# A change to a kernel

A Trainium2 kernel in raw Bass. Each change is traced through the code before it is run; then its result is given, and at the end why.

## The inputs

From the reference program:

~~~python
kernel_name = 'mk_seq_preln_d1_jaxref_r2_aa6592'
_drawn_inputs = setup_inputs
def setup_inputs(seed: int=0):
    np.random.seed(seed)
    _w = jnp.asarray
    def _L0_attn_setup():
        import jax, jax.numpy as jnp
        import numpy as np
        BATCH, SEQ, D_MODEL = (4, 1024, 512)
        D_STATE, D_CONV = (16, 4)
        def _silu(u):
            return u * jax.nn.sigmoid(u)
        key = jax.random.key(seed)
        ks = jax.random.split(key, 6)
        s = 0.02
        x = jax.random.normal(ks[0], (BATCH, SEQ, D_MODEL), jnp.float32)
        in_proj_w = jax.random.normal(ks[1], (2 * D_MODEL, D_MODEL), jnp.float32) * s
        conv_w = jax.random.normal(ks[2], (D_MODEL, D_CONV), jnp.float32) * s
        conv_b = jax.random.normal(ks[3], (D_MODEL,), jnp.float32) * s
        x_proj_w = jax.random.normal(ks[4], (2 * D_STATE + 1, D_MODEL), jnp.float32) * s
        A_log = jnp.log(jnp.broadcast_to(jnp.arange(1, D_STATE + 1, dtype=jnp.float32), (D_MODEL, D_STATE)))
        D_param = jnp.ones((D_MODEL,), jnp.float32)
        out_proj_w = jax.random.normal(ks[5], (D_MODEL, D_MODEL), jnp.float32) * s
        return {'x': x, 'in_proj_w': in_proj_w, 'conv_w': conv_w, 'conv_b': conv_b, 'x_proj_w': x_proj_w, 'A_log': A_log, 'D_param': D_param, 'out_proj_w': out_proj_w}
    _L0_attn_in = _L0_attn_setup()
    def _L0_ffn_setup():
        import jax, jax.numpy as jnp
        import numpy as np
        TOP_K = 2
        EPS = 1e-10
        key = jax.random.key(seed)
        k1, k2, k3, k4 = jax.random.split(key, 4)
        B, S, H, E = (4, 1024, 512, 8)
        tokens = jax.random.normal(k1, (B, S, H), dtype=jnp.float32)
        router_w = jax.random.normal(k2, (E, H), dtype=jnp.float32) * (1.0 / np.sqrt(H))
        router_b = jax.random.normal(k3, (E,), dtype=jnp.float32) * 0.01
        expert_weights = jax.random.normal(k4, (E, H, H), dtype=jnp.float32) * (1.0 / np.sqrt(H))
        return {'tokens': tokens, 'router_w': router_w, 'router_b': router_b, 'expert_weights': expert_weights}
    _L0_ffn_in = _L0_ffn_setup()
    _d = {'L0_attn_x': _L0_attn_in['x'], 'L0_attn_in_proj_w': _L0_attn_in['in_proj_w'], 'L0_attn_conv_w': _L0_attn_in['conv_w'], 'L0_attn_conv_b': _L0_attn_in['conv_b'], 'L0_attn_x_proj_w': _L0_attn_in['x_proj_w'], 'L0_attn_A_log': _L0_attn_in['A_log'], 'L0_attn_D_param': _L0_attn_in['D_param'], 'L0_attn_out_proj_w': _L0_attn_in['out_proj_w'], 'L0_ffn_router_w': _L0_ffn_in['router_w'], 'L0_ffn_router_b': _L0_ffn_in['router_b'], 'L0_ffn_expert_weights': _L0_ffn_in['expert_weights']}
    _x0 = _d['L0_attn_x']
    _d['L0_attn_x'] = jax.random.normal(jax.random.fold_in(jax.random.key(seed), 1), (8, 1024, 512), dtype=_x0.dtype)
    del _x0
    return _d
def setup_inputs(seed=0):
    import zlib
    import numpy as np
    out = dict(_drawn_inputs(seed))
    spreads = {'L0_attn_D_param': (1.0, 0.6)}
    factors = {'L0_attn_in_proj_w': 2.886,
     'L0_attn_conv_w': 3.533,
     'L0_attn_conv_b': 3.38,
     'L0_attn_x_proj_w': 8.0,
     'L0_attn_A_log': 8.0,
     'L0_attn_out_proj_w': 2.727}
    for name, (base, spread) in spreads.items():
        noise = np.random.default_rng([zlib.crc32(name.encode()), seed]).standard_normal(out[name].shape)
        drawn = base * np.exp(spread * noise) if base else spread * noise
        out[name] = jnp.asarray(drawn.astype(out[name].dtype))
    for name, factor in factors.items():
        out[name] = (out[name] * factor).astype(out[name].dtype)
    return out
~~~

## The kernel

This version passes the check below. Parts that the changes do not touch are left out, as marked.

~~~python
import concourse.bass as bass
from concourse import mybir
from contextlib import ExitStack
def mamba_moe_kernel(nc, x, in_w, conv_w, conv_b, xp_w, a_log, d_param, out_w,
                     router_w, router_b, expert_w, out):
    fp32 = mybir.dt.float32
    u32 = mybir.dt.uint32
    i32 = mybir.dt.int32
    AX = mybir.AxisListType
    ALU = mybir.AluOpType
    ACT = mybir.ActivationFunctionType
    P = 128
    TOKENS, D = x.shape
    SEQ = 1024
    T = 512
    Q = T // P
    C = D // P
    N = a_log.shape[1]
    TAPS = conv_w.shape[1]
    E = expert_w.shape[0]
    BLOCKS = TOKENS // T
    BATCHES = TOKENS // SEQ
    LN_EPS = 1e-5
    EPS = 1e-10
    ROWS = 2
    UR = 4
    M = 2 * C
    TOP = 2
    SQ = SEQ // P
    CAP = SEQ
    XT = TOP * SQ + E
    HALF_XT = XT // 2
    REGION = E * CAP
    RESULTS = XT * P
    prep = {n: [] for n in range(N)}
    post = {n: [] for n in range(N)}
    prep[3] += [("load_x", 0), ("load_x", 1)]
    prep[5] += [("norm_stat", 0), ("norm_rstd", 0), ("norm_stat", 1), ("norm_rstd", 1),
                ("norm_apply", 0), ("norm_apply", 1), ("norm_T", 0), ("norm_T", 1), ("load_x", 2), ("load_x", 3),
                ("norm_evict", 0), ("norm_evict", 1)]
    prep[6] += [("norm_stat", 2), ("norm_rstd", 2), ("norm_stat", 3), ("norm_rstd", 3),
                ("norm_apply", 2), ("norm_apply", 3), ("norm_T", 2), ("norm_T", 3),
                ("norm_evict", 2), ("norm_evict", 3), ("conv_edge", 0)]
    for m, (n, later) in enumerate([(6, 7), (7, 7), (7, 8), (8, 8), (8, 9), (9, 10), (9, 10), (10, 11)]):
        prep[n].append(("project", m))
        prep[later].append(("project_evict", m))
        if m < C:
            prep[later].append(("conv", m))
    prep[11] += [("silu", 0)]
    prep[12] += [("dt_project", 0), ("b_project", 0)]
    prep[13] += [("dt_exp", 0), ("dt_plus", 0), ("b_scale", 0), ("b_store", 0),
                 ("c_project", 0), ("c_project", 1)]
    prep[14] += [("c_evict", 0), ("c_evict", 1)]
    post[0] += [("load_res", 0), ("load_res", 1),
                ("y_T", 0), ("y_T", 1), ("y_skip", 0), ("y_skip", 1), ("y_T", 2), ("y_T", 3),
                ("y_gate", 0), ("y_gate", 1), ("y_skip", 2), ("y_skip", 3), ("y_gate", 2), ("y_gate", 3)]
    route = [[("residual", q), ("rstd2", q), ("norm2", q), ("norm2_T", q), ("norm2_evict", q), ("router", q),
              ("gate_logits", q), ("gate_exp", q), ("gate_top", q), ("gate_weights", q), ("rank", q),
              ("row_of", q), ("scatter", q)] for q in range(Q)]
    post[1] += [("out_project", 0)] + route[0][:2] + [("store_x1", 0), ("out_project", 1)] + route[0][2:5]
    post[2] += route[1][:2] + [("store_x1", 1), ("load_res", 2)] + route[0][5:10] + route[0][10:]
    post[3] += [("out_project", 2)] + route[1][2:6] + [("load_res", 3)] + route[2][:2] + [("store_x1", 2)] + route[1][6:10]
    post[4] += route[1][10:] + [("out_project", 3)] + route[2][2:6] + route[3][:2] + [("store_x1", 3)]
    post[5] += route[2][6:]
    post[6] += route[3][2:8]
    post[7] += route[3][8:]
    xpert = {n: [] for n in range(N)}
    where = [0, 0, 3, 6, 7, 8, 9, 11, 12, 13, 14, 15]
    assert len(where) == HALF_XT and not XT % 2
    for i, n in enumerate(where):
        if i == 0:
            xpert[n] += [("rows_load", 0), ("rows_T", 0), ("rows_evict", 0), ("rows_load", 1)]
        if i + 1 < HALF_XT:
            xpert[n] += [("rows_T", i + 1), ("rows_evict", i + 1)]
        if i + 2 < HALF_XT:
            xpert[n] += [("rows_load", i + 2)]
        xpert[n] += [("expert", i), ("expert_evict", i), ("rows_store", i)]
    comb = {n: [] for n in range(N)}
    for q in range(Q):
        comb[3 * q + 1] += [("fetch", q), ("gather", q, 0)]
        comb[3 * q + 2] += [("add_row", q, 0), ("gather", q, 1)]
        comb[3 * q + 3] += [("add_row", q, 1), ("store", q)]
    def spread(lists, parts):
        n = len(lists)
        return [lists[n * i // parts:n * (i + 1) // parts] for i in range(parts)]
    def iteration(j, half):
        def on(first, last):
            return not isinstance(j, int) or first <= j <= last
        scan, tail = on(0, BLOCKS - 1), on(1, BLOCKS)
        do_prep, do_post = on(-1, BLOCKS - 2), on(1, BLOCKS)
        do_xpert, do_comb = on(3, BLOCKS + 2), on(5, BLOCKS + 4)
        steps = []
        if half == 1 and on(3, BLOCKS + 3):
            steps += [("slots_age", 0)]
        if half == 1 and on(1, BLOCKS + 1):
            steps += [("new_sequence", 0)]
        for n in range(N):
            side = [x for x, do in ((comb[n], do_comb), (post[n], do_post), (prep[n], do_prep), (xpert[n], do_xpert)) if do]
            side = [spread(x, C) for x in side]
            m, blk = (N - 1, -1) if n == 0 else (n - 1, 0)
            summing = tail if n == 0 else scan
            if summing:
                steps += [("h_T", m, 0, blk), ("h_T", m, 1, blk)]
            if scan and n + 1 < N:
                steps.append(("load_b", n + 1, 0))
            elif do_prep and n + 1 == N:
                steps.append(("load_b", 0, 1))
            for c in range(C):
                if scan:
                    steps += [("decay", n, c), ("u", n, c), ("scan", n, c)]
                if summing:
                    steps.append(("h_sum", m, c, blk))
                    if c + 2 < Q:
                        steps.append(("h_T", m, c + 2, blk))
                if n:
                    for x in side:
                        steps += x[c]
            if n == 0:
                for x in side:
                    steps += sum(x, [])
            if scan:
                steps.append(("keep_h", n))
        return steps
    WORK = 4
    TAKES = {"norm_T": "norm_evict", "project": "project_evict", "dt_project": "dt_plus", "b_project": "b_scale",
             "c_project": "c_evict", "y_T": "y_skip", "out_project": "residual", "norm2_T": "norm2_evict",
             "router": "gate_logits", "rank": "row_of", "rows_T": "rows_evict", "expert": "expert_evict"}
    LOOP_FROM = 7
    def takes(j):
        out, freed = [], set()
        for s in iteration(j, j % 2):
            if s[0] in TAKES:
                if len(out) >= WORK:
                    old = out[-WORK]
                    assert (TAKES[old[0]], old[1]) in freed, (s, old)
                out.append(s)
            freed.add(s[:2])
        return {s: k for k, s in enumerate(out)}
    ORDINAL = {j: takes(j) for j in range(-1, max(BLOCKS + 5, LOOP_FROM + 2))}
    FIRST_USE = {j: sum(len(ORDINAL[i]) for i in range(-1, j)) for j in ORDINAL}
    LOOP_USES = len(ORDINAL[LOOP_FROM]) if BLOCKS > LOOP_FROM + 1 else WORK
    assert LOOP_USES % WORK == 0
    def use_of(j, half, key):
        if isinstance(j, int):
            k = FIRST_USE[j] + ORDINAL[j][key]
            return k % WORK, k // WORK
        at = LOOP_FROM if half == 1 else LOOP_FROM + 1
        k = FIRST_USE[at] + ORDINAL[at][key]
        return k % WORK, (j - at) * (LOOP_USES // WORK) + k // WORK
    ctx = ExitStack()
    with ctx:
        def sb(name, shape, dt=fp32):
            return ctx.enter_context(nc.sbuf_tensor(name, shape, dt))
        def sem(name):
            return ctx.enter_context(nc.semaphore(name))
# ... lines 156 to 164 left out
        neg_a = sb("neg_a", [P, C, N])
        ident = sb("ident", [P, P])
        earlier = sb("earlier", [P, P])
        ones = sb("ones", [P, P])
        lane = sb("lane", [P, E])
        tile_no = sb("tile_no", [1, XT])
        minus_half = sb("minus_half", [P, 1])
# ... lines 172 to 191 left out
        x1 = sb("x1", [P, 2, D])
        stat2 = sb("stat2", [P, Q, 6])
        mv2 = sb("mv2", [P, Q, 2])
        veps2 = sb("veps2", [P, Q])
        rstd2 = sb("rstd2", [P, Q])
        xn2 = sb("xn2", [P, D])
        xn2T = sb("xn2T", [P, C, P])
        logit = sb("logit", [P, E])
        top_logit = sb("top_logit", [P, 8])
# ... lines 201 to 207 left out
        pick = sb("pick", [P, SQ, TOP, E])
        mask = sb("mask", [P, E])
        mask_sum = sb("mask_sum", [P, E])
# ... lines 211 to 220 left out
        tiles_f = sb("tiles_f", [P, E])
        tiles_to = sb("tiles_to", [P, E])
        shift = sb("shift", [P, E])
        token_shift = sb("token_shift", [P, SQ, TOP, E])
        result_f = sb("result_f", [P, SQ, TOP])
        past = sb("past", [1, XT, E])
        expert_f = sb("expert_f", [1, XT])
        before_f = sb("before_f", [1, XT])
        row_f = sb("row_f", [1, XT])
# ... lines 230 to 233 left out
        ye = sb("ye", [P, D])
        x_out = sb("x_out", [P, D])
        y_row = sb("y_row", [P, D])
        def bank(name):
            return ctx.enter_context(nc.psum_tensor(name, [P, 512], fp32))
        decay_bank = [bank(f"decay{i}") for i in range(2)]
        hT_bank = [bank(f"hT{i}") for i in range(2)]
        work_bank = [bank(f"work{i}") for i in range(WORK)]
        b_dram = nc.dram_tensor("b_scratch", [2, N, T], fp32, kind="Internal").ap()
        x1_dram = nc.dram_tensor("x1_scratch", [TOKENS, D], fp32, kind="Internal").ap()
        row_dram = nc.dram_tensor("row_scratch", [2 * REGION, D], fp32, kind="Internal").ap()
        res_dram = nc.dram_tensor("result_scratch", [2 * RESULTS, D], fp32, kind="Internal").ap()
# ... lines 246 to 272 left out
        summed = sem("summed")
        y_gated = sem("y_gated")
        res_loaded = [sem(f"res_loaded{i}") for i in range(2)]
        x1_stored = [sem(f"x1_stored{i}") for i in range(2)]
        stat2_half = sem("stat2_half")
        stat2_ready = sem("stat2_ready")
        veps2_ready = sem("veps2_ready")
        rstd2_ready = sem("rstd2_ready")
        xn2_ready = sem("xn2_ready")
# ... lines 282 to 289 left out
        row_step = sem("row_step")
        row_summed = sem("row_summed")
        rows_ready = sem("rows_ready")
        scattered = sem("scattered")
        aged = sem("aged")
        flipped = sem("flipped")
        table_step = sem("table_step")
# ... lines 297 to 302 left out
        GATE_STEPS, WEIGHT_STEPS, TABLE_STEPS, AGE_STEPS = 5, 9, 19, 3
        WEIGHT_LOADS = 9
        ZERO_LOADS = 9
        def wait(eng, s, value):
            if not isinstance(value, int) or value > 0:
                eng.wait_ge(s, value)
        def hold(eng, s, value):
            wait(eng, s, value)
            eng.nop(nofuse=True)
        def wait_full(eng, j, half, key):
            bank_no, before = use_of(j, half, key)
            eng.wait_ge(work_full[bank_no], before + 1)
            return work_bank[bank_no], work_free[bank_no]
        def wait_product(eng, j, half, key, ps=None):
            bank_no, before = use_of(j, half, key)
            if work_bank[bank_no] is not ps:
                eng.wait_ge(work_full[bank_no], before + 1)
        def wait_used(eng, j, half, key, ps=None):
            bank_no, before = use_of(j, half, key)
            if work_bank[bank_no] is not ps:
                eng.wait_ge(work_free[bank_no], before + 1)
        def run(eng, steps_of):
            looped = max(BLOCKS - LOOP_FROM - 1, 0) // 2
            for j in range(-1, LOOP_FROM):
                steps_of(j, j % 2, j // 2, iteration(j, j % 2))
            if looped:
                with eng.Fori(0, looped) as b:
                    odd, even = 2 * b + LOOP_FROM, 2 * b + LOOP_FROM + 1
                    steps_of(odd, 1, b + LOOP_FROM // 2, iteration(odd, 1))
                    steps_of(even, 0, b + LOOP_FROM // 2 + 1, iteration(even, 0))
            for j in range(LOOP_FROM + 2 * looped, BLOCKS + 5):
                steps_of(j, j % 2, j // 2, iteration(j, j % 2))
        block = ctx.enter_context(nc.Block())
        @block.sync
        def _(sync):
# ... lines 338 to 346 left out
            def steps_of(j, half, pair, steps):
                p, r = j + 1, j - 1
                for s in steps:
                    if s[0] == "load_x":
# ... lines 351 to 354 left out
                        elif not isinstance(j, int) or j >= 0:
                            bank_no, before = use_of(j - 1, 1 - half, ("norm_T", q + 2))
                            hold(sync, work_full[bank_no], before + 1)
                        sync.dma_start(xn[:, q % 2, :], x[bass.ds(p * T + q * P, P), :]).then_inc(x_loaded[q % 2], 16)
                    elif s[0] == "load_res":
                        q = s[1]
                        hold(sync, x1_stored[q % 2], 16 * (2 * r + q // 2))
                        if q >= 2:
                            hold(sync, xn2_ready, r * Q + q - 1)
                        sync.dma_start(x1[:, q % 2, :], x[bass.ds(r * T + q * P, P), :]).then_inc(res_loaded[q % 2], 16)
                    elif s[0] == "store_x1":
                        q = s[1]
                        bank_no, before = use_of(j, half, ("out_project", q))
                        hold(sync, work_free[bank_no], before + 1)
                        sync.dma_start(x1_dram[bass.ds(r * T + q * P, P), :], x1[:, q % 2, :]).then_inc(x1_stored[q % 2], 16)
                    elif s[0] == "b_store":
                        bank_no, before = use_of(j, half, ("b_project", 0))
                        hold(sync, work_free[bank_no], before + 1)
                        sync.dma_start(b_dram[1 - half].rearrange("n (a b) -> n a b", a=2), b_rows).then_inc(b_stored, 16)
                    elif s[0] == "load_b":
                        n, of = s[1], j + s[2]
                        hold(sync, b_stored, 16 * (of + 1))
                        hold(sync, u_ready, (of * N + n - ROWS + 1) * C)
                        sync.dma_start(b_ring[:, n % ROWS, :], b_dram[(half + s[2]) % 2, n:n + 1, :].to_broadcast([P, T])).then_inc(b_loaded[n % ROWS], 16)
                    elif s[0] == "rows_load":
                        i = s[1]
                        if i == 0:
                            hold(sync, table_step, (pair - 1 + half) * TABLE_STEPS)
                            hold(sync, scattered, 16 * TOP * SQ * (pair - 1 + half))
                            if isinstance(j, int) and j == 3:
                                sync.wait_ge(rows_zeroed, 16 * ZERO_LOADS)
                        if i == 0 and (not isinstance(j, int) or j > 3):
# ... lines 387 to 392 left out
                        row = sync.value_load(tile_row[0:1, at:at + 1], min_val=0, max_val=2 * REGION - P)
                        sync.dma_start(xe[:], row_dram[bass.ds(row, P), :]).then_inc(rows_loaded, 16)
                    elif s[0] == "rows_store":
                        i = s[1]
# ... lines 397 to 417 left out
        def _(pool):
# ... lines 419 to 440 left out
            def steps_of(j, half, pair, steps):
                p, r = j + 1, j - 1
                for s in steps:
# ... lines 444 to 489 left out
                        def link(ins):
                            count[0] += 1
                            ins.then_inc(weight_step, 1)
                            hold(pool, weight_step, tile * WEIGHT_STEPS + count[0])
# ... lines 494 to 510 left out
                    elif s[0] == "scatter":
# ... lines 512 to 516 left out
                        if isinstance(j, int) and j == 1 and q == 0:
                            pool.wait_ge(rows_zeroed, 16 * ZERO_LOADS)
                        for k in range(TOP):
                            nc.gpsimd.indirect_dma_start(row_dram[:, :], bass.IndirectOffsetOnAxis(ap=row_at[:, at, k:k + 1], axis=0),
                                                         xn2[:], None).then_inc(scattered, 16)
                    elif s[0] == "gather":
                        q, k = s[1], s[2]
                        at = q + (1 - half) * Q
                        if q == 0 and k == 0:
                            hold(pool, rows_stored, 16 * XT * (pair - 2 + half))
                            if half == 1:
                                hold(pool, aged, (pair - 1 + half) * AGE_STEPS)
                        hold(pool, row_added, TOP * ((j - 5) * Q + q) + k)
                        nc.gpsimd.indirect_dma_start(y_row[:], None, res_dram[:, :],
                                                     bass.IndirectOffsetOnAxis(ap=rows_of[1][:, at, k:k + 1], axis=0)).then_inc(gathered, 16)
            run(pool, steps_of)
        @block.scalar
# ... lines 534 to 618 left out
        def _(dve):
# ... lines 620 to 622 left out
            def steps_of(j, half, pair, steps):
                p, r = j + 1, j - 1
                for s in steps:
# ... lines 626 to 696 left out
                    elif s[0] == "y_skip":
                        q = s[1]
                        ps, free = wait_full(dve, j, half, ("y_T", q))
                        if q == 0:
# ... lines 701 to 703 left out
                            else:
                                wait_product(dve, j - 1, 1 - half, ("out_project", Q - 1), ps)
                        nc.vector.tensor_tensor(out=y2[:, :, q * P:(q + 1) * P], in0=ps[:].rearrange("p (k t) -> p k t", k=C),
                                                in1=xc[:, 1 - half, :, q * P:(q + 1) * P], op=ALU.add).then_inc(free, 1)
                    elif s[0] == "residual":
                        q = s[1]
                        ps, free = wait_full(dve, j, half, ("out_project", q))
                        dve.wait_ge(res_loaded[q % 2], 16 * (2 * r + q // 2 + 1))
                        nc.vector.tensor_tensor(out=x1[:, q % 2, :], in0=ps[:], in1=x1[:, q % 2, :], op=ALU.add).then_inc(free, 1)
                        wait_used(dve, j, half, ("out_project", q))
                        nc.vector.bn_stats(out=stat2[:, q, :], in_=x1[:, q % 2, :]).then_inc(stat2_half, 1)
                        hold(dve, stat2_half, r * Q + q + 1)
                        nc.vector.bn_aggr(out=mv2[:, q, :], in_=stat2[:, q, :]).then_inc(stat2_ready, 1)
                    elif s[0] == "norm2":
                        q = s[1]
                        dve.wait_ge(rstd2_ready, r * Q + q + 1)
                        dve.wait_ge(stat2_ready, r * Q + q + 1)
                        wait(dve, scattered, 16 * TOP * (r * Q + q))
                        if q:
                            wait_product(dve, j, half, ("norm2_T", q - 1))
                        nc.vector.tensor_scalar(xn2[:], x1[:, q % 2, :], mv2[:, q, 0:1], rstd2[:, q:q + 1], ALU.subtract, ALU.mult).then_inc(xn2_ready, 1)
                    elif s[0] == "gate_logits":
                        q = s[1]
                        ps, free = wait_full(dve, j, half, ("router", q))
                        nc.vector.tensor_tensor(out=logit[:], in0=ps[:, 0:E], in1=b_router[:], op=ALU.add).then_inc(free, 1)
                        bank_no, before = use_of(j, half, ("router", q))
                        hold(dve, work_free[bank_no], before + 1)
                        base = (r * Q + q) * GATE_STEPS
                        nc.vector.max(top_logit[:], logit[:]).then_inc(gate_step, 1)
                        dve.wait_ge(gate_step, base + 1)
                        nc.vector.tensor_scalar(neg_top[:], top_logit[:, 0:1], -1.0, None, ALU.mult).then_inc(logits_ready, 1)
                    elif s[0] == "gate_top":
                        q = s[1]
# ... lines 737 to 777 left out
                    elif s[0] == "new_sequence":
                        if not isinstance(j, int) or j >= 3:
                            base = (pair - 1) * TABLE_STEPS
                            count = [0]
                            def link(ins):
                                count[0] += 1
                                ins.then_inc(table_step, 1)
                                dve.wait_ge(table_step, base + count[0])
                            dve.wait_ge(fill_ready, pair)
                            link(nc.vector.tensor_scalar(tiles_i[:], fill[:], 7, None, ALU.arith_shift_right))
                            link(nc.vector.tensor_copy(tiles_f[:], tiles_i[:]))
                            link(nc.vector.tensor_tensor_scan(out=tiles_to[:], data0=ones[:, 0:E], data1=tiles_f[:], initial=0.0,
                                                              op0=ALU.mult, op1=ALU.add))
                            link(nc.vector.tensor_tensor(out=shift[:], in0=tiles_to[:], in1=tiles_f[:], op=ALU.subtract))
                            link(nc.vector.scalar_tensor_tensor(out=shift[:], in0=shift[:], scalar=float(P), in1=row_base[:, 0:E],
                                                                op0=ALU.mult, op1=ALU.subtract))
                            link(nc.vector.tensor_tensor(out=token_shift[:], in0=pick[:],
                                                         in1=shift[:].rearrange("p (a b e) -> p a b e", a=1, b=1).to_broadcast([P, SQ, TOP, E]), op=ALU.mult))
                            link(nc.vector.tensor_reduce(result_f[:], token_shift[:], AX.X, ALU.add))
                            link(nc.vector.scalar_tensor_tensor(out=result_f[:], in0=result_f[:], scalar=row_base[:, E:E + 1], in1=row_f32[:],
                                                                op0=ALU.add, op1=ALU.add))
                            link(nc.vector.tensor_copy(rows_of[0][:], result_f[:]))
                            if not isinstance(j, int) or j > 3:
                                dve.wait_ge(rows_stored, 16 * HALF_XT * (j - 3))
                            link(nc.vector.tensor_tensor(out=past[:], in0=tiles_to[0:1, :].rearrange("p (a e) -> p a e", a=1).to_broadcast([1, XT, E]),
                                                         in1=tile_no[:].rearrange("p (i a) -> p i a", a=1).to_broadcast([1, XT, E]), op=ALU.is_le))
                            link(nc.vector.tensor_reduce(expert_f[:], past[:], AX.X, ALU.add))
                            link(nc.vector.tensor_tensor(out=past[:], in0=past[:],
                                                         in1=tiles_f[0:1, :].rearrange("p (a e) -> p a e", a=1).to_broadcast([1, XT, E]), op=ALU.mult))
                            link(nc.vector.tensor_reduce(before_f[:], past[:], AX.X, ALU.add))
                            link(nc.vector.scalar_tensor_tensor(out=row_f[:], in0=expert_f[:], scalar=float(CAP // P), in1=before_f[:],
                                                                op0=ALU.mult, op1=ALU.subtract))
                            link(nc.vector.tensor_tensor(out=row_f[:], in0=row_f[:], in1=tile_no[:], op=ALU.add))
                            link(nc.vector.tensor_scalar(row_f[:], row_f[:], float(REGION // P - 1), None, ALU.min))
                            link(nc.vector.tensor_scalar(tile_row[:], row_f[:], float(P), row_base[0:1, 0:1], ALU.mult, ALU.add))
                            link(nc.vector.tensor_scalar(tile_expert[:], expert_f[:], float(E - 1), None, ALU.min))
                            nc.vector.tensor_copy(tiles_i[:], fill[:]).then_inc(table_step, 1)
                            dve.wait_ge(table_step, base + TABLE_STEPS)
                            assert count[0] == TABLE_STEPS - 1, count[0]
                        if not isinstance(j, int) or j < BLOCKS:
                            wait(dve, rows_ready, (j - 1) * Q)
                            nc.vector.tensor_tensor(out=row_base[:], in0=row_flip[:], in1=row_base[:], op=ALU.subtract).then_inc(flipped, 1)
                    elif s[0] == "add_row":
                        q, k = s[1], s[2]
# ... lines 822 to 832 left out
        def _(pe):
            pe.wait_ge(const_step, 13)
            pe.wait_ge(weights_loaded, 16 * WEIGHT_LOADS)
            def take(j, half, key):
                bank_no, before = use_of(j, half, key)
                wait(pe, work_free[bank_no], before)
                return work_bank[bank_no], work_full[bank_no]
            def product(ps, left, right):
                for k in range(C):
                    last = nc.tensor.matmul(ps, left(k), right(k), start=(k == 0), stop=(k == C - 1))
                return last
            def transposes(ps, tile):
                for k in range(C):
                    last = nc.tensor.transpose(ps[:, k * P:(k + 1) * P], tile(k), ident[:])
                return last
            def steps_of(j, half, pair, steps):
                p, r = j + 1, j - 1
                for s in steps:
# ... lines 851 to 877 left out
                    elif s[0] == "c_project":
                        ps, full = take(j, half, s)
                        for i in range(2):
                            q = 2 * s[1] + i
                            last = product(ps[:, i * N:(i + 1) * N], lambda k: xc[:, 1 - half, k, q * P:(q + 1) * P],
                                           lambda k: w_xp[:, k, N:2 * N])
                        last.then_inc(full, 1)
                    elif s[0] == "y_T":
                        q = s[1]
                        ps, full = take(j, half, s)
                        pe.wait_ge(summed, (r * N + N - 1) * Q + q + 1)
                        transposes(ps[:], lambda k: acc[:, q, k * P:(k + 1) * P]).then_inc(full, 1)
                    elif s[0] == "out_project":
                        q = s[1]
                        ps, full = take(j, half, s)
                        pe.wait_ge(y_gated, r * Q + q + 1)
                        product(ps[:], lambda k: y2[:, k, q * P:(q + 1) * P], lambda k: w_out[:, k, :]).then_inc(full, 1)
                    elif s[0] == "norm2_T":
                        q = s[1]
                        ps, full = take(j, half, s)
                        pe.wait_ge(xn2_ready, r * Q + q + 1)
                        transposes(ps[:], lambda k: xn2[:, k * P:(k + 1) * P]).then_inc(full, 1)
                    elif s[0] == "router":
                        q = s[1]
                        ps, full = take(j, half, s)
                        wait_used(pe, j, half, ("norm2_T", q), ps)
                        product(ps[:, 0:E], lambda k: xn2T[:, k, :], lambda k: w_router[:, k, :]).then_inc(full, 1)
                    elif s[0] == "rank":
                        q = s[1]
                        at = q + (1 - half) * Q
                        ps, full = take(j, half, s)
                        pe.wait_ge(mask_ready, r * Q + q + 1)
                        nc.tensor.matmul(ps[:, 0:E], earlier[:], mask[:], start=True, stop=(at == 0))
                        if at:
                            nc.tensor.matmul(ps[:, 0:E], ones[:], mask_sum[:], start=False, stop=True)
                        last = nc.tensor.matmul(ps[:, E:2 * E], ones[:], mask[:], start=True, stop=(at == 0))
                        if at:
                            last = nc.tensor.matmul(ps[:, E:2 * E], ones[:], mask_sum[:], start=False, stop=True)
                        last.then_inc(full, 1)
                    elif s[0] == "rows_T":
                        i = s[1]
                        ps, full = take(j, half, s)
                        pe.wait_ge(rows_loaded, 16 * ((j - 3) * HALF_XT + i + 1))
                        transposes(ps[:], lambda k: xe[:, k * P:(k + 1) * P]).then_inc(full, 1)
                    elif s[0] == "expert":
                        i = s[1]
# ... lines 924 to 929 left out
                        ps, full = take(j, half, s)
                        wait_used(pe, j, half, ("rows_T", i), ps)
                        product(ps[:], lambda k: xeT[:, i % 2, k, :],
                                lambda k: w_exp[:, bass.ds(expert, 1), k * D:(k + 1) * D].rearrange("p a n -> p (a n)")).then_inc(full, 1)
            run(pe, steps_of)
_INS = ['x', 'in_w', 'conv_w', 'conv_b', 'xp_w', 'a_log', 'd_param', 'out_w', 'router_w', 'router_b', 'expert_w']
def kernel(**inputs):
# ... lines 937 to 957 left out
    for name in _INS:
        v = _np.ascontiguousarray(given[name])
        arrays[f"in_{name}"] = v
        args.append(nc.dram_tensor(f"in_{name}", v.shape, _mybir.dt.from_np(v.dtype), kind="ExternalInput").ap())
    out = nc.dram_tensor("out", given['x'].shape, _mybir.dt.from_np(given['x'].dtype), kind="ExternalOutput").ap()
# ... lines 963 to 966 left out
~~~

## The check

Each version is built for the chip and then run in the instruction-level simulator with its race detector on. The run must end, and the outputs must be finite and agree with the reference within bounds. A version can fail by a data race, a semaphore race, a deadlock, NaN or inf, wrong values, a read of memory that it has not written, or a refusal by the build. The simulator fills memory that was never written with NaN and refuses most reads of bytes that still belong to an earlier tile. The race detector takes semaphore waits and drains, with what follows from them, as order. Queue order serves between TensorE's matmuls and transposes, except in the row-tile case below; on another engine it does not order a compute instruction's write after an earlier compute instruction's read, whatever the distance. It also counts as data races, when nothing orders them, two engines on one PSUM bank and 32-partition quadrant, reads included; two matmuls from different row tiles of one tiling mode into one bank and quadrant; and two Pool instructions in which different Q7 cores both read or both write the same 16 partitions, the cores being counted from each operand's start partition. A wait on an engine's compute instruction covers its earlier compute instructions. Most reads of SBUF or PSUM bytes last written under another tensor's name are refused, padding included.

## Change 1, to the kernel above

~~~diff
--- before.py
+++ after.py
@@ -32,71 +32,52 @@
     HALF_XT = XT // 2
     REGION = E * CAP
     RESULTS = XT * P
-    prep = {n: [] for n in range(N)}
-    post = {n: [] for n in range(N)}
-    prep[3] += [("load_x", 0), ("load_x", 1)]
-    prep[5] += [("norm_stat", 0), ("norm_rstd", 0), ("norm_stat", 1), ("norm_rstd", 1),
-                ("norm_apply", 0), ("norm_apply", 1), ("norm_T", 0), ("norm_T", 1), ("load_x", 2), ("load_x", 3),
-                ("norm_evict", 0), ("norm_evict", 1)]
-    prep[6] += [("norm_stat", 2), ("norm_rstd", 2), ("norm_stat", 3), ("norm_rstd", 3),
-                ("norm_apply", 2), ("norm_apply", 3), ("norm_T", 2), ("norm_T", 3),
-                ("norm_evict", 2), ("norm_evict", 3), ("conv_edge", 0)]
-    for m, (n, later) in enumerate([(6, 7), (7, 7), (7, 8), (8, 8), (8, 9), (9, 10), (9, 10), (10, 11)]):
-        prep[n].append(("project", m))
-        prep[later].append(("project_evict", m))
+    prep, post, experts, comb = [], [], [], []
+    for q in range(Q):
+        at = [18, 20, 26, 28][q]
+        prep += [([8, 9, 19, 21][q], ("load_x", q)), (at - 4, ("norm_stat", q)), (at - 4, ("norm_rstd", q)),
+                 (at - 2, ("norm_apply", q)), (at, ("norm_T", q)), (at + 1, ("norm_evict", q))]
+    prep += [(29, ("conv_edge", 0))]
+    for m in range(M):
+        at = 30 + 2 * m
+        prep += [(at, ("project", m)), (at + 2, ("project_evict", m))]
         if m < C:
-            prep[later].append(("conv", m))
-    prep[11] += [("silu", 0)]
-    prep[12] += [("dt_project", 0), ("b_project", 0)]
-    prep[13] += [("dt_exp", 0), ("dt_plus", 0), ("b_scale", 0), ("b_store", 0),
-                 ("c_project", 0), ("c_project", 1)]
-    prep[14] += [("c_evict", 0), ("c_evict", 1)]
-    post[0] += [("load_res", 0), ("load_res", 1),
-                ("y_T", 0), ("y_T", 1), ("y_skip", 0), ("y_skip", 1), ("y_T", 2), ("y_T", 3),
-                ("y_gate", 0), ("y_gate", 1), ("y_skip", 2), ("y_skip", 3), ("y_gate", 2), ("y_gate", 3)]
-    route = [[("residual", q), ("rstd2", q), ("norm2", q), ("norm2_T", q), ("norm2_evict", q), ("router", q),
-              ("gate_logits", q), ("gate_exp", q), ("gate_top", q), ("gate_weights", q), ("rank", q),
-              ("row_of", q), ("scatter", q)] for q in range(Q)]
-    post[1] += [("out_project", 0)] + route[0][:2] + [("store_x1", 0), ("out_project", 1)] + route[0][2:5]
-    post[2] += route[1][:2] + [("store_x1", 1), ("load_res", 2)] + route[0][5:10] + route[0][10:]
-    post[3] += [("out_project", 2)] + route[1][2:6] + [("load_res", 3)] + route[2][:2] + [("store_x1", 2)] + route[1][6:10]
-    post[4] += route[1][10:] + [("out_project", 3)] + route[2][2:6] + route[3][:2] + [("store_x1", 3)]
-    post[5] += route[2][6:]
-    post[6] += route[3][2:8]
-    post[7] += route[3][8:]
-    xpert = {n: [] for n in range(N)}
-    where = [0, 0, 3, 6, 7, 8, 9, 11, 12, 13, 14, 15]
-    assert len(where) == HALF_XT and not XT % 2
-    for i, n in enumerate(where):
-        if i == 0:
-            xpert[n] += [("rows_load", 0), ("rows_T", 0), ("rows_evict", 0), ("rows_load", 1)]
+            prep += [(at + 3, ("conv", m))]
+    prep += [(46, ("silu", 0)), (48, ("dt_project", 0)), (50, ("b_project", 0)), (50, ("dt_exp", 0)), (52, ("dt_plus", 0)),
+             (53, ("b_scale", 0)), (54, ("b_store", 0)), (55, ("c_project", 0)), (56, ("c_project", 1)),
+             (57, ("c_evict", 0)), (58, ("c_evict", 1))]
+    for q in range(Q):
+        at = [4, 7, 12, 16][q]
+        post += [(q, ("y_T", q)), (q + 1, ("y_skip", q)), (q + 2, ("y_gate", q)), ([0, 0, 9, 12][q], ("load_res", q)),
+                 (at, ("out_project", q)), (at + 2, ("residual", q)), (at + 2, ("rstd2", q)), (at + 3, ("store_x1", q))]
+        at = [10, 23, 36, 49][q]
+        post += [(at, ("load_x1", q)), (at + 2, ("norm2", q)), (at + 3, ("norm2_T", q)), (at + 4, ("norm2_evict", q)),
+                 (at + 5, ("router", q)), (at + 6, ("gate_logits", q)), (at + 7, ("gate_exp", q)), (at + 8, ("gate_top", q)),
+                 (at + 9, ("gate_weights", q)), (at + 11, ("rank", q)), (at + 12, ("row_of", q)), (at + 13, ("scatter", q))]
+    experts += [(7, ("rows_load", 0)), (9, ("rows_T", 0)), (9, ("rows_load", 1)), (10, ("rows_evict", 0))]
+    for i, at in enumerate([11, 14, 19, 22, 25, 28, 47, 53, 55, 57, 60, 62]):
         if i + 1 < HALF_XT:
-            xpert[n] += [("rows_T", i + 1), ("rows_evict", i + 1)]
+            experts += [(at, ("rows_T", i + 1)), (at + 1, ("rows_evict", i + 1))]
         if i + 2 < HALF_XT:
-            xpert[n] += [("rows_load", i + 2)]
-        xpert[n] += [("expert", i), ("expert_evict", i), ("rows_store", i)]
-    comb = {n: [] for n in range(N)}
+            experts += [(at, ("rows_load", i + 2))]
+        experts += [(at, ("expert", i)), (min(at + 2, N * C - 1), ("expert_evict", i)), (min(at + 3, N * C - 1), ("rows_store", i))]
     for q in range(Q):
-        comb[3 * q + 1] += [("fetch", q), ("gather", q, 0)]
-        comb[3 * q + 2] += [("add_row", q, 0), ("gather", q, 1)]
-        comb[3 * q + 3] += [("add_row", q, 1), ("store", q)]
-    def spread(lists, parts):
-        n = len(lists)
-        return [lists[n * i // parts:n * (i + 1) // parts] for i in range(parts)]
+        at = [8, 21, 34, 47][q]
+        comb += [(at, ("fetch", q)), (at, ("gather", q, 0)), (at + 3, ("add_row", q, 0)), (at + 4, ("gather", q, 1)),
+                 (at + 7, ("add_row", q, 1)), (at + 8, ("store", q))]
     def iteration(j, half):
         def on(first, last):
             return not isinstance(j, int) or first <= j <= last
         scan, tail = on(0, BLOCKS - 1), on(1, BLOCKS)
         do_prep, do_post = on(-1, BLOCKS - 2), on(1, BLOCKS)
-        do_xpert, do_comb = on(3, BLOCKS + 2), on(5, BLOCKS + 4)
+        side = sum([x for x, do in ((comb, on(5, BLOCKS + 4)), (post, do_post), (prep, do_prep),
+                                    (experts, on(3, BLOCKS + 2))) if do], [])
+        if half == 1:
+            side = [(6, ("slots_age", 0))] * on(3, BLOCKS + 3) + [(6, ("new_sequence", 0))] * on(1, BLOCKS + 1) + side
+        place = {at: [s for a, s in side if a == at] for at in range(N * C)}
+        assert sum(len(x) for x in place.values()) == len(side)
         steps = []
-        if half == 1 and on(3, BLOCKS + 3):
-            steps += [("slots_age", 0)]
-        if half == 1 and on(1, BLOCKS + 1):
-            steps += [("new_sequence", 0)]
         for n in range(N):
-            side = [x for x, do in ((comb[n], do_comb), (post[n], do_post), (prep[n], do_prep), (xpert[n], do_xpert)) if do]
-            side = [spread(x, C) for x in side]
             m, blk = (N - 1, -1) if n == 0 else (n - 1, 0)
             summing = tail if n == 0 else scan
             if summing:
@@ -112,12 +93,7 @@
                     steps.append(("h_sum", m, c, blk))
                     if c + 2 < Q:
                         steps.append(("h_T", m, c + 2, blk))
-                if n:
-                    for x in side:
-                        steps += x[c]
-            if n == 0:
-                for x in side:
-                    steps += sum(x, [])
+                steps += place[n * C + c]
             if scan:
                 steps.append(("keep_h", n))
         return steps
@@ -165,7 +141,7 @@
         neg_a = sb("neg_a", [P, C, N])
         ident = sb("ident", [P, P])
         earlier = sb("earlier", [P, P])
-        ones = sb("ones", [P, P])
+        ones = sb("ones", [P, E])
         lane = sb("lane", [P, E])
         tile_no = sb("tile_no", [1, XT])
         minus_half = sb("minus_half", [P, 1])
@@ -194,7 +170,7 @@
         mv2 = sb("mv2", [P, Q, 2])
         veps2 = sb("veps2", [P, Q])
         rstd2 = sb("rstd2", [P, Q])
-        xn2 = sb("xn2", [P, D])
+        xn2 = sb("xn2", [P, 2, D])
         xn2T = sb("xn2T", [P, C, P])
         logit = sb("logit", [P, E])
         top_logit = sb("top_logit", [P, 8])
@@ -221,9 +197,7 @@
         tiles_f = sb("tiles_f", [P, E])
         tiles_to = sb("tiles_to", [P, E])
         shift = sb("shift", [P, E])
-        token_shift = sb("token_shift", [P, SQ, TOP, E])
         result_f = sb("result_f", [P, SQ, TOP])
-        past = sb("past", [1, XT, E])
         expert_f = sb("expert_f", [1, XT])
         before_f = sb("before_f", [1, XT])
         row_f = sb("row_f", [1, XT])
@@ -234,6 +208,8 @@
         ye = sb("ye", [P, D])
         x_out = sb("x_out", [P, D])
         y_row = sb("y_row", [P, D])
+        token_shift = y_row[:, 0:SQ * TOP * E].rearrange("p (t k e) -> p t k e", t=SQ, k=TOP)
+        past = y_row[0:1, SQ * TOP * E:SQ * TOP * E + XT * E].rearrange("p (i e) -> p i e", i=XT)
         def bank(name):
             return ctx.enter_context(nc.psum_tensor(name, [P, 512], fp32))
         decay_bank = [bank(f"decay{i}") for i in range(2)]
@@ -273,6 +249,7 @@
         summed = sem("summed")
         y_gated = sem("y_gated")
         res_loaded = [sem(f"res_loaded{i}") for i in range(2)]
+        x1_loaded = [sem(f"x1_loaded{i}") for i in range(2)]
         x1_stored = [sem(f"x1_stored{i}") for i in range(2)]
         stat2_half = sem("stat2_half")
         stat2_ready = sem("stat2_ready")
@@ -359,14 +336,18 @@
                     elif s[0] == "load_res":
                         q = s[1]
                         hold(sync, x1_stored[q % 2], 16 * (2 * r + q // 2))
-                        if q >= 2:
-                            hold(sync, xn2_ready, r * Q + q - 1)
                         sync.dma_start(x1[:, q % 2, :], x[bass.ds(r * T + q * P, P), :]).then_inc(res_loaded[q % 2], 16)
                     elif s[0] == "store_x1":
                         q = s[1]
                         bank_no, before = use_of(j, half, ("out_project", q))
                         hold(sync, work_free[bank_no], before + 1)
                         sync.dma_start(x1_dram[bass.ds(r * T + q * P, P), :], x1[:, q % 2, :]).then_inc(x1_stored[q % 2], 16)
+                    elif s[0] == "load_x1":
+                        q = s[1]
+                        hold(sync, x1_stored[q % 2], 16 * (2 * r + q // 2 + 1))
+                        if q >= 2 or not isinstance(j, int) or j > 1:
+                            hold(sync, scattered, 16 * TOP * (r * Q + q - 1))
+                        sync.dma_start(xn2[:, q % 2, :], x1_dram[bass.ds(r * T + q * P, P), :]).then_inc(x1_loaded[q % 2], 16)
                     elif s[0] == "b_store":
                         bank_no, before = use_of(j, half, ("b_project", 0))
                         hold(sync, work_free[bank_no], before + 1)
@@ -518,14 +499,16 @@
                             pool.wait_ge(rows_zeroed, 16 * ZERO_LOADS)
                         for k in range(TOP):
                             nc.gpsimd.indirect_dma_start(row_dram[:, :], bass.IndirectOffsetOnAxis(ap=row_at[:, at, k:k + 1], axis=0),
-                                                         xn2[:], None).then_inc(scattered, 16)
+                                                         xn2[:, q % 2, :], None).then_inc(scattered, 16)
                     elif s[0] == "gather":
                         q, k = s[1], s[2]
                         at = q + (1 - half) * Q
                         if q == 0 and k == 0:
                             hold(pool, rows_stored, 16 * XT * (pair - 2 + half))
                             if half == 1:
-                                hold(pool, aged, (pair - 1 + half) * AGE_STEPS)
+                                hold(pool, aged, pair * AGE_STEPS)
+                                if not isinstance(j, int) or j <= BLOCKS + 1:
+                                    hold(pool, table_step, pair * TABLE_STEPS)
                         hold(pool, row_added, TOP * ((j - 5) * Q + q) + k)
                         nc.gpsimd.indirect_dma_start(y_row[:], None, res_dram[:, :],
                                                      bass.IndirectOffsetOnAxis(ap=rows_of[1][:, at, k:k + 1], axis=0)).then_inc(gathered, 16)
@@ -718,10 +701,8 @@
                         q = s[1]
                         dve.wait_ge(rstd2_ready, r * Q + q + 1)
                         dve.wait_ge(stat2_ready, r * Q + q + 1)
-                        wait(dve, scattered, 16 * TOP * (r * Q + q))
-                        if q:
-                            wait_product(dve, j, half, ("norm2_T", q - 1))
-                        nc.vector.tensor_scalar(xn2[:], x1[:, q % 2, :], mv2[:, q, 0:1], rstd2[:, q:q + 1], ALU.subtract, ALU.mult).then_inc(xn2_ready, 1)
+                        dve.wait_ge(x1_loaded[q % 2], 16 * (2 * r + q // 2 + 1))
+                        nc.vector.tensor_scalar(xn2[:, q % 2, :], xn2[:, q % 2, :], mv2[:, q, 0:1], rstd2[:, q:q + 1], ALU.subtract, ALU.mult).then_inc(xn2_ready, 1)
                     elif s[0] == "gate_logits":
                         q = s[1]
                         ps, free = wait_full(dve, j, half, ("router", q))
@@ -791,20 +772,20 @@
                             link(nc.vector.tensor_tensor(out=shift[:], in0=tiles_to[:], in1=tiles_f[:], op=ALU.subtract))
                             link(nc.vector.scalar_tensor_tensor(out=shift[:], in0=shift[:], scalar=float(P), in1=row_base[:, 0:E],
                                                                 op0=ALU.mult, op1=ALU.subtract))
-                            link(nc.vector.tensor_tensor(out=token_shift[:], in0=pick[:],
+                            link(nc.vector.tensor_tensor(out=token_shift, in0=pick[:],
                                                          in1=shift[:].rearrange("p (a b e) -> p a b e", a=1, b=1).to_broadcast([P, SQ, TOP, E]), op=ALU.mult))
-                            link(nc.vector.tensor_reduce(result_f[:], token_shift[:], AX.X, ALU.add))
+                            link(nc.vector.tensor_reduce(result_f[:], token_shift, AX.X, ALU.add))
                             link(nc.vector.scalar_tensor_tensor(out=result_f[:], in0=result_f[:], scalar=row_base[:, E:E + 1], in1=row_f32[:],
                                                                 op0=ALU.add, op1=ALU.add))
                             link(nc.vector.tensor_copy(rows_of[0][:], result_f[:]))
                             if not isinstance(j, int) or j > 3:
                                 dve.wait_ge(rows_stored, 16 * HALF_XT * (j - 3))
-                            link(nc.vector.tensor_tensor(out=past[:], in0=tiles_to[0:1, :].rearrange("p (a e) -> p a e", a=1).to_broadcast([1, XT, E]),
+                            link(nc.vector.tensor_tensor(out=past, in0=tiles_to[0:1, :].rearrange("p (a e) -> p a e", a=1).to_broadcast([1, XT, E]),
                                                          in1=tile_no[:].rearrange("p (i a) -> p i a", a=1).to_broadcast([1, XT, E]), op=ALU.is_le))
-                            link(nc.vector.tensor_reduce(expert_f[:], past[:], AX.X, ALU.add))
-                            link(nc.vector.tensor_tensor(out=past[:], in0=past[:],
+                            link(nc.vector.tensor_reduce(expert_f[:], past, AX.X, ALU.add))
+                            link(nc.vector.tensor_tensor(out=past, in0=past,
                                                          in1=tiles_f[0:1, :].rearrange("p (a e) -> p a e", a=1).to_broadcast([1, XT, E]), op=ALU.mult))
-                            link(nc.vector.tensor_reduce(before_f[:], past[:], AX.X, ALU.add))
+                            link(nc.vector.tensor_reduce(before_f[:], past, AX.X, ALU.add))
                             link(nc.vector.scalar_tensor_tensor(out=row_f[:], in0=expert_f[:], scalar=float(CAP // P), in1=before_f[:],
                                                                 op0=ALU.mult, op1=ALU.subtract))
                             link(nc.vector.tensor_tensor(out=row_f[:], in0=row_f[:], in1=tile_no[:], op=ALU.add))
@@ -896,7 +877,7 @@
                         q = s[1]
                         ps, full = take(j, half, s)
                         pe.wait_ge(xn2_ready, r * Q + q + 1)
-                        transposes(ps[:], lambda k: xn2[:, k * P:(k + 1) * P]).then_inc(full, 1)
+                        transposes(ps[:], lambda k: xn2[:, q % 2, k * P:(k + 1) * P]).then_inc(full, 1)
                     elif s[0] == "router":
                         q = s[1]
                         ps, full = take(j, half, s)
@@ -909,10 +890,10 @@
                         pe.wait_ge(mask_ready, r * Q + q + 1)
                         nc.tensor.matmul(ps[:, 0:E], earlier[:], mask[:], start=True, stop=(at == 0))
                         if at:
-                            nc.tensor.matmul(ps[:, 0:E], ones[:], mask_sum[:], start=False, stop=True)
-                        last = nc.tensor.matmul(ps[:, E:2 * E], ones[:], mask[:], start=True, stop=(at == 0))
+                            nc.tensor.matmul(ps[:, 0:E], ones[:, 0:1].to_broadcast([P, P]), mask_sum[:], start=False, stop=True)
+                        last = nc.tensor.matmul(ps[:, E:2 * E], ones[:, 0:1].to_broadcast([P, P]), mask[:], start=True, stop=(at == 0))
                         if at:
-                            last = nc.tensor.matmul(ps[:, E:2 * E], ones[:], mask_sum[:], start=False, stop=True)
+                            last = nc.tensor.matmul(ps[:, E:2 * E], ones[:, 0:1].to_broadcast([P, P]), mask_sum[:], start=False, stop=True)
                         last.then_inc(full, 1)
                     elif s[0] == "rows_T":
                         i = s[1]
~~~

### Trace

**Step 1. Hunks in order.**
- Scheduling: `prep`, `post`, `experts` and `comb` become (slot, step) lists placed at slot n*C+c, 64 slots. Work-bank order changes.
- `new_sequence` and `slots_age` move to slot 6.
- `ones` shrinks to [P, E]; `xn2` becomes [P, 2, D].
- `token_shift` and `past` become views of `y_row`.
- New semaphores `x1_loaded[2]`.
- `load_res` loses its `xn2_ready` hold.
- New `load_x1`: DMA from `x1_dram` into `xn2[:, q % 2]`.
- Scatter reads `xn2[:, q % 2]`.
- Gather gains a `table_step` hold.
- `norm2` works in place in `xn2`, and loses its `scattered` and `norm2_T` waits.
- `norm2_T` indexes `xn2` by parity; `rank` uses a broadcast of `ones[:, 0:1]`.

**Step 2. Slot range and bank rotation.** The largest slots are 63 (`min(at + 3, N * C - 1)`), 62 (scatter 3) and 58 (`c_evict`), so the sum assertion holds. TOKENS is 8192 and BLOCKS is 16. The loop covers j = 7..14, with 16 prep, 20 post and 24 expert takes: 60, divisible by 4.

The four-back assertion, full iteration:
- out0 at slot 4 needs y_skip 0 at 1. exp0 at 11 needs residual 0 at 6. out2 at 12 needs residual 1 at 9.
- At 28, router1, norm_T3, rows_T6 and exp5 need evictions at 26, 27, 27 and 27.
- exp7 at 53 needs dt_plus at 52. router3 at 54 needs b_scale at 53. exp8 at 55 needs expert_evict 7, appended earlier in slot 55.
- exp11 at 62 needs expert_evict 9 at 59.

The prep-only, prep+post and experts-only variants also keep each release ahead of its take. The assertion holds.

**Step 3. Shared storage in `y_row`.** `token_shift` takes columns 0..127 and `past` 128..319 of 512. Could a gather overwrite them? At j=5, pair is 2; `new_sequence` has base 19 and ends at 38, and gather holds `table_step` at 2*19 = 38. At j=17 both still run. The earlier DVE reader, `add_row` at slot 54, precedes the first `link`, whose `dve.wait_ge(table_step, base + count[0])` covers earlier DVE instructions before `token_shift` is written. Each view is written before its reduction. Closed.

**Step 4. `ones`.** The scan uses `ones[:, 0:E]`, which still fits. The stationary operand `ones[:, 0:1].to_broadcast([P, P])` has column step 0 and the same all-one value; dim 0 still steps partitions. Initialisation is left out; no fault shows in the printed lines.

**Step 5. `load_x1` data.** Store slots are 7, 10, 15 and 19; load slots 10, 23, 36 and 49. `hold(sync, x1_stored[q % 2], 16 * (2 * r + q // 2 + 1))` orders the DRAM write before the read. `x1_loaded` is split by parity, and `norm2` waits on the exact count. The PE reader of the old half precedes its scatter through eviction, router, rank and row. That leaves the scatter's own read to order.

**Step 6. The `scattered` count.** Let tile t = r*Q+q. `load_x1` of t executes `hold(sync, scattered, 16 * TOP * (r * Q + q - 1))`, 32*(t-1), meaning tiles 0..t-2. Can tile t-1 already be adding to that semaphore?

First trip, j=1, q=2: the wait is for 32, meant as tile 0's two DMAs. Scatter 0 sits in slot 23; scatter 1 and load_x1 2 both sit in slot 36, on different engines. What must precede scatter 1? Its chain goes back through rank 1, `norm2` 1 and load_x1 1, and load_x1 1 at j=1 has no `scattered` hold at all. No printed line makes Pool wait for scatter 0 before issuing scatter 1. So 64 units can be arriving while sync waits for 32, and part of tile 1's increments can stand in for tile 0's.

Middle trip, j=7, q=2, t=26: the wait is 32*25. Tile 25 is scattered in the same iteration's slot 36, and its chain guarantees only tiles through 23 complete before it is issued. Tiles 24 and 25 can overlap.

The old `wait(dve, scattered, 16 * TOP * (r * Q + q))` counted every scatter issued before that tile, so no later increment could mix in. That wait is removed. The Trainium skill's DMA page says that two in-flight DMAs sharing a semaphore can satisfy a count early, and that queue order does not order completions. Lines 512 to 516 of the scatter branch are left out; on the printed lines this is an ambiguous wait, and `xn2[:, 0]` could be overwritten while being scattered.

**Step 7. `rows_load`'s use of the same semaphore.** At j=3 it waits for 8 tiles at slot 7. Tile 8's load follows on the same sync queue, so tile 8 cannot be scattered before that hold ends. This count stays exact.

**Step 8. `load_res` without its hold.** `residual` increments `free`, then `bn_stats` reads x1. `store_x1` waits only for that `free`, and `load_res` q+2 waits only for the store. The old `xn2_ready` hold covered `bn_stats`. In scanning iterations, `load_b` holds `u_ready` before slots 9 and 12, which may cover it; the issuing engine of u is left out. At j=16, scan and prep are both off, so no `load_b` exists. There load_res 2 (slot 9) is not ordered after bn_stats 0 (slot 6) by a printed line, and `fetch` between them is left out. This is a possible data race on x1 late in the run.

**Step 9. Deadlock.** The new printed waits point to steps earlier in the common list: scatter q-2 before load_x1 q, table before gather, store before load. No cycle appears.

**Step 10. Weighing.** Banks, aliases and shapes close. Two orders were lost: the exact `scattered` count, from j=1 on, and `bn_stats` against the x1 reload, plain only at j=16. The first is met earlier and recurs in every block. The forecast is a semaphore race on `scattered`; a data race is the second possibility, and unseen holds in the scatter branch are the main route to a pass.

Verdict before the run: it fails with a semaphore race (chance of passing: 24 in 100).

### Result

The version failed with a semaphore race.

~~~text
SemaphoreRace: Pool (I-5148) increments semaphore 159:scattered from 32 to 48 and is not ordered after SP (I-264)'s wait for it >= 32, which can be met by Pool (I-5070) (incremented it to 16), Pool (I-5073) (incremented it to 32) and also by Pool (I-5073) (incremented it to 32) and this update: on hardware the wait may pass after either.
~~~

## Trying a fix

Step 6 found this fault: SP (I-264)'s `scattered` wait for 32 is `load_x1` 2 at j=1. Pool (I-5070) and (I-5073) are tile 0's scatters, and (I-5148), 32 to 48, is tile 1's first. Pool must complete each tile before scattering the next. Step 8's lost `bn_stats` order is mended too.

~~~diff
--- before.py
+++ after.py
@@ -337,4 +337,5 @@
                         q = s[1]
                         hold(sync, x1_stored[q % 2], 16 * (2 * r + q // 2))
+                        hold(sync, stat2_half, r * Q + q - 1)
                         sync.dma_start(x1[:, q % 2, :], x[bass.ds(r * T + q * P, P), :]).then_inc(res_loaded[q % 2], 16)
                     elif s[0] == "store_x1":
@@ -498,4 +499,5 @@
                         if isinstance(j, int) and j == 1 and q == 0:
                             pool.wait_ge(rows_zeroed, 16 * ZERO_LOADS)
+                        hold(pool, scattered, 16 * TOP * (r * Q + q))
                         for k in range(TOP):
                             nc.gpsimd.indirect_dma_start(row_dram[:, :], bass.IndirectOffsetOnAxis(ap=row_at[:, at, k:k + 1], axis=0),
~~~

Before tile t, Pool waits for 32*t, which counts every increment issued so far, so tile t's increments follow all that the SP wait counted. The wait in `rows_load` gains the same order. The new `stat2_half` count names `bn_stats` two tiles back, at least three slots before the reload, so no cycle appears. The risk left is a hidden fault in left-out steps whose waits relied on the old `norm2` order or step order. Chance of passing: 77 in 100.

The patched version passed the check.

The run confirms the Pool hold as a cure. The added `stat2_half` hold was never run alone, so step 8's race is not proven, and the patched version was not run on a chip. With each scatter waiting for all earlier ones, Pool gives up the overlap between two tiles' scatters. Raising the `load_x1` count to `16 * TOP * (r * Q + q)` would be another place, at the cost of loading beside scatter t-1.

## Why change 1 failed

An increment that could meet a wait for at least a count in place of one that it counts must be ordered after that wait, or after the increments that it counts; the message reports one that is ordered after neither. The Trainium skill's DMA page agrees, since two DMAs in flight on one semaphore can fill a count early. Before the change, `norm2` counted every earlier scatter before it wrote the next tile. On a chip the load could overwrite `xn2[:, 0, :]` while tile 0's scatter still reads it.

The trace in hindsight. Step 6 decided it, and its middle trip recounts too: tile 26 waits for 32*25, while tile 25's load guaranteed only tiles through 23. Step 6 rested partly on the left-out lines 512 to 516; the message settles that they give no protecting wait. Step 4 left initialisation open, and step 8 left open the engine of `u` and the `fetch` lines. Step 8's possible second fault, the x1 reload against `bn_stats` at j=16, never showed in a run; the patched version closes that order with `hold(sync, stat2_half, r * Q + q - 1)`, so the runs do not tell whether it would have failed without it.

To carry over. When a change double-buffers a tile and relaxes a DMA semaphore's wait by one tile, check whether the newer tile's DMA can add to the same semaphore both before the wait for the older one has passed and before the increments which that wait counts have arrived. Order after either one is enough; the hold on Pool gives the second.
